# A change to a kernel

A Trainium2 kernel in raw Bass for eight cores. Each change is traced through the code before it is run; then its result is given, and at the end why.

## The inputs

From the reference program:

~~~python
kernel_name = 'mk_recurrent_d1_jaxref_r8_6a5a20'
~~~

The reference program's inputs, by name, type and shape, before any split over the cores:

~~~text
L0_attn_hidden_states: float32 [4, 1024, 256]
L0_attn_Wq: float32 [256, 2048]
L0_attn_bq: float32 [2048]
L0_attn_Wcmp: float32 [256, 1]
L0_attn_bcmp: float32 [1]
L0_attn_Wk: float32 [256, 128]
L0_attn_bk: float32 [128]
L0_attn_Wv: float32 [256, 128]
L0_attn_bv: float32 [128]
L0_attn_Wlk: float32 [256, 2048]
L0_attn_blk: float32 [2048]
L0_attn_Wlv: float32 [256, 2048]
L0_attn_blv: float32 [2048]
L0_attn_qn_w: float32 [128]
L0_attn_kn_w: float32 [128]
L0_attn_Wo: float32 [2048, 256]
L0_attn_bo: float32 [256]
L0_ffn_W1: float32 [1024, 256]
L0_ffn_W2: float32 [256, 1024]
L0_ffn_W3: float32 [1024, 256]
~~~

## The kernel

This version passes the check below. Parts that the changes do not touch are left out, as marked.

~~~python
from contextlib import ExitStack
import concourse.bass as bass
from concourse import mybir
F32, F16, BF16 = mybir.dt.float32, mybir.dt.float16, mybir.dt.bfloat16
ALU, ACT, AX = mybir.AluOpType, mybir.ActivationFunctionType, mybir.AxisListType
B, S, HID, NH, D, FF = 4, 1024, 256, 16, 128, 1024
CORES = 8
PARTS = CORES // B
P = 128
RATIO, TOPK = 4, 8
HALF = D // 4
ROT = 2 * HALF
KC = HID // P
NT = S // P
OWN = S // PARTS
QT = OWN // P
KVR = OWN + P
KT = KVR // P
C = S // RATIO
CT = P // RATIO
# ... lines 21 to 27 left out
FC = FF // P
W = 512
TILES = NH * QT
HG = W // D
# ... lines 32 to 35 left out
RMS_EPS, LN_EPS, DEN_MIN = 1e-6, 1e-5, 1e-9
NEG = -1e30
PICKED = 1e30
FWHT_SCALE = float(FF) ** -0.5
EXP = ACT.Exp
# ... lines 41 to 49 left out
CS, CS_COLS = layout((("ident", P), ("keep", P), ("next", P), ("group", CT), ("had", P), ("natural", C // P * C)))
BF, BF_COLS = layout((("ident", P), ("mask_l", 2 * 2 * P), ("mask_s", MS[QT])))
ET = C // P
# ... lines 53 to 70 left out
PROJ, TURN, VAL, HAD, FFU, DOWN, WOUT = range(7)
HALVES = 2
HW = OWN // HALVES
HT = HW // P
FILL = 5
STEPS = {HAD: (38, 39, 40, 41), DOWN: (50, 54, 57, 60),
# ... lines 77 to 83 left out
def timetable():
    jobs = {m: [] for m in range(START, LAST)}
    for n, (_, _, _, ready) in enumerate(CHAIN):
        for kind, m in ((TURN, ready), (PROJ, ready - AHEAD["project"])):
# ... lines 88 to 94 left out
    for kind, steps in STEPS.items():
        for n, m in enumerate(steps):
            jobs[m].append((kind, n))
    jobs[START] = [(PROJ, 0), (PROJ, 1), (FFU, 0), (FFU, 1), (FFU, 2), (TURN, 0), (TURN, 1), (PROJ, 2), (FFU, 3),
                   (FFU, 4), (TURN, 2), (PROJ, 3), (PROJ, 4), (PROJ, 5)]
    return jobs
JOBS = timetable()
ORDER = [j for m in sorted(JOBS) for j in JOBS[m]]
PLACE = {j: n for n, j in enumerate(ORDER)}
def up_of(n):
    side, r = divmod(n, HALVES * FC // 2)
    return r // (FC // 2), side * (FC // 2) + r % (FC // 2)
def units_at(task, m):
    return [n for n, c in enumerate(CHAIN) if c[3] - AHEAD[task] == m]
def program(nc, x, xown, wqkv, qkb, wo, w1t, w3t, w2t, small, consts, spread, tables, masks, out):
    ctx = ExitStack()
    with ctx:
        def sb(name, shape, dt):
            return ctx.enter_context(nc.sbuf_tensor(name, shape, dt))
        def bank(name):
# ... lines 115 to 121 stand in the diff
        uph, upl = sb("uph", [P, 2, KC, FF // 2], F16), sb("upl", [P, 2, KC, FF // 2], F16)
        xio = stg[0][:, 0:QT * HID].rearrange("p (t h) -> p t h", t=QT)
        f_z = stg[0][:, QT * HID:2 * QT * HID].rearrange("p (t h) -> p t h", t=QT)
        gate = stg[1][:, 0:QT * HID].rearrange("p (t h) -> p t h", t=QT)
        sums = sb("sums", [P, QT, HID], F32)
# ... lines 127 to 135 left out
        xnh, xnl = sb("xnh", [P, KC, KVR], F16), sb("xnl", [P, KC, KVR], F16)
        xqh, xql = sb("xqh", [P, KC, OWN], F16), sb("xql", [P, KC, OWN], F16)
        xqf = sb("xqf", [P, KC, OWN], F32)
        wst = sb("wst", [P, 3, KC, W], F32)
        wch, wcl = sb("wch", [P, 2, 3, KC, W], F16), sb("wcl", [P, 2, 3, KC, W], F16)
        qkb_in = sb("qkb_in", [P, 2, W], F32)
        bvh = sb("bvh", [P, NH], F32)
        qh, ql = sb("qh", [P, 2, HG, P], F16), sb("ql", [P, 2, HG, P], F16)
        kh, kl = sb("kh", [P, HG, KVR], F16), sb("kl", [P, HG, KVR], F16)
        vf = sb("vf", [P, KT, HG, D], F32)
        YB, SB, FB = 5, 2, 4
        y = sb("y", [P, YB, HG, D], F32)
        sq = sb("sq", [P, SB, HG, D], F32)
        ss = sb("ss", [P, FB, HG], F32)
        rk = sb("rk", [P, FB, HG], F32)
        rot1, rot2 = sb("rot1", [P, HG, ROT], F32), sb("rot2", [P, HG, 2, HALF], F32)
# ... lines 152 to 161 stand in the diff
        early, _ = layout((("x", NT * HID), ("dot", 2 * HID), ("bd", NT * CT), ("ent", KC * C), ("lw", RATIO * NT),
                           ("lg", NT), ("gm", NT), ("gs", NT), ("gr", NT), ("spread", RATIO * P)))
# ... lines 164 to 170 stand in the diff
        xrow = scrap("x").rearrange("p (t h) -> p t h", t=NT)
        angles = scrap("tables").rearrange("p (t a d) -> p t a d", t=TAB, a=3)
        c_dot, c_lg = scrap("dot").rearrange("p (b h) -> p b h", b=2), scrap("lg")
# ... lines 174 to 178 left out
        by_tile = "p (e d) -> p e d"
        c_y, c_sq, c_t1, c_t2 = (scrap(n).rearrange(by_tile, e=ET) for n in ("y", "sq", "t1", "t2"))
        c_s, c_r = scrap("s"), scrap("r")
        ckh, ckl = sb("ckh", [P, C], F16), sb("ckl", [P, C], F16)
# ... lines 183 to 195 stand in the diff
        def par(name, rows=slice(0, P)):
            a, b = SM[name]
            return sml[rows, a:b]
        def cst(name, rows=slice(0, P)):
            a, b = CS[name]
            return cs[rows, a:b]
        ident, keep, following = cst("ident"), cst("keep"), cst("next")
        natural = cst("natural").rearrange("p (e c) -> p e c", e=ET)
# ... lines 204 to 209 left out
        SC = [bank("score0"), bank("score1"), bank("score2")]
        T = bank("turn")
        X = bank("context")
        LG, WT = slice(0, RATIO * NT), slice(RATIO * NT, RATIO * NT + NT)
        late_in = sem("late_in")
        consts_in, small_in, tables_in, spread_in, masks_in = (
            sem("consts_in"), sem("small_in"), sem("tables_in"), sem("spread_in"), sem("masks_in"))
        x_in = [sem("x_in0"), sem("x_in1")]
        w_in = [sem("wq_in"), sem("wk_in"), sem("wv_in")]
        b_in = [sem("bq_in"), sem("bk_in")]
# ... lines 220 to 227 stand in the diff
        ln_stats, ln_aggr, ln_log, ln_rstd, xn_rows = (
            sem("ln_stats"), sem("ln_aggr"), sem("ln_log"), sem("ln_rstd"), sem("xn_rows"))
        xt_done, xth_done, xtl_done = sem("xt_done"), sem("xth_done"), sem("xtl_done")
        xqt_done, xqh_done, xqf_done, xql_done = sem("xqt_done"), sem("xqh_done"), sem("xqf_done"), sem("xql_done")
        lg_done, lt_done, c_step, lw_sub, lw_exp, lw_done, wt_done, bd_done, ent_done, ent_copied = (
            sem("lg_done"), sem("lt_done"), sem("c_step"), sem("lw_sub"), sem("lw_exp"), sem("lw_done"),
            sem("wt_done"), sem("bd_done"), sem("ent_done"), sem("ent_copied"))
        cv_rows, cv_turned, cv_done = sem("cv_rows"), sem("cv_turned"), sem("cv_done")
        ckv_done, ck_sq, ck_log, ck_rstd, ck_step, ck_turned, ckh_done, comp_done = (
            sem("ckv_done"), sem("ck_sq"), sem("ck_log"), sem("ck_rstd"), sem("ck_step"), sem("ck_turned"),
            sem("ckh_done"), sem("comp_done"))
        w_hi = [sem("wq_hi"), sem("wk_hi"), sem("wv_hi")]
        w_lo = [sem("wq_lo"), sem("wk_lo"), sem("wv_lo")]
        proj_done, biased, squared, summed = sem("proj_done"), sem("biased"), sem("squared"), sem("summed")
        fac_log, fac_done, q_negated = sem("fac_log"), sem("fac_done"), sem("q_negated")
        rot_parts, rotated, k_scaled = sem("rot_parts"), sem("rotated"), sem("k_scaled")
        hi_done, lo_done, v_done = sem("hi_done"), sem("lo_done"), sem("v_done")
        scores_done, top8_done, locmax_done, max_done, exp_done = (
            sem("scores_done"), sem("top8_done"), sem("locmax_done"), sem("max_done"),
            sem("exp_done"))
        sum_sel, den_done, sel_done, p_ready, turned, pt_ready, pv_done, ctx_done = (
            sem("sum_sel"), sem("den_done"), sem("sel_done"), sem("p_ready"), sem("turned"), sem("pt_ready"),
            sem("pv_done"), sem("ctx_done"))
        th_done, gate_done, hid_done = sem("th_done"), sem("gate_done"), sem("hid_done")
# ... lines 252 to 254 left out
        def bank_of(kind, n):
            return J[PLACE[kind, n] % len(J)]
# ... lines 257 to 267 left out
        QUERY_BANK = (SC[2], X)
# ... lines 269 to 336 left out
        def _(pool):
# ... lines 338 to 341 left out
            def rotate(n):
# ... lines 343 to 347 left out
                of = y[:, n % YB, :, :]
# ... lines 349 to 360 left out
            def k_scale(n):
                pool.wait_ge(fac_done, n + 1)
                pool.wait_ge(rotated, n + 1)
                to = y[:, n % YB, :, :]
                pool.tensor_tensor(to, to, per_head(rk[:, n % FB, :]), ALU.mult).then_inc(k_scaled, 1)
            def scale(m):
                q, g, t, h = split_tile(m)
                if q and SEEN[t] < CHUNKS[t] * P:
                    pool.wait_ge(turned, m - HG + 1)
                    pool.memset(prob[:, h, SEEN[t]:CHUNKS[t] * P], 0.0)
                pool.wait_ge(sel_done, m + 1)
                by_itself(pool)
                pool.tensor_scalar(prob[:, h, C:W], prob[:, h, C:W], rden[:, h, 1:2], 1.0,
                                   ALU.mult, ALU.mult).then_inc(p_ready, 1)
            def up_low(s):
                n, k = divmod(s, KC)
                pool.wait_ge(up_hi, s + 1)
                pool.tensor_tensor(upl[:, n, k, :], (w1f, w3f)[n][:, k, FF // 2:FF], uph[:, n, k, :],
                                   ALU.subtract).then_inc(up_lo, 1)
            def output_low(g):
                pool.wait_ge(wo_hi, g + 1)
                heads = slice(g * HG, g * HG + HG)
                pool.tensor_tensor(wo_halves[g][:, 1, :, :], wof[:, heads, :], wo_halves[g][:, 0, :, :],
                                   ALU.subtract).then_inc(wo_lo, 1)
            def context_low(q):
                pool.wait_ge(ctx_hi, q + 1)
                if q >= 2:
# ... lines 388 to 393 stand in the diff
                pool.wait_ge(s_done, (NG - 2) * QT + t + 1)
                pool.tensor_tensor(sums[:, t, :], sums[:, t, :], gate[:, t, :], ALU.mult).then_inc(z_done, 1)
                pool.wait_ge(z_done, t + 1)
                pool.tensor_tensor(xio[:, t, :], xio[:, t, :], sums[:, t, :], ALU.add).then_inc(base_done, 1)
            def hadamard_stage(n, minus):
                src, dst = stg[n % 2], stg[1 - n % 2]
                r = (1 << n) * HID
# ... lines 401 to 406 left out
                if minus:
                    pool.tensor_tensor(o[:, :, 1, :], a[:, :, 0, :], a[:, :, 1, :], ALU.subtract).then_inc(had_step, 1)
                else:
                    pool.tensor_tensor(o[:, :, 0, :], a[:, :, 0, :], a[:, :, 1, :], ALU.add).then_inc(had_step, 1)
            def rope_tables(first, of, count, w, ws, done):
                at = slice(first, first + count)
# ... lines 413 to 416 left out
                cos = angles[:, of:of + count, 0:1, :].broadcast_to(four)
                pool.tensor_tensor(tabc[:, at, 0:ROT].rearrange("p t (a d) -> p t a d", a=2), cos, by_row(w),
                                   ALU.mult).then_inc(done, 1)
                pool.tensor_tensor(tabs[:, at, :].rearrange("p t (a d) -> p t a d", a=2), angles[:, of:of + count, 1:3, :],
                                   by_row(ws), ALU.mult).then_inc(done, 1)
            pool.memset(eps_c[:, 0:1], LN_EPS)
            pool.memset(eps_c[:, 1:2], RMS_EPS)
            pool.memset(eps_c[:, 2:3], RMS_EPS * D).then_inc(set_done, 1)
# ... lines 425 to 430 stand in the diff
            pool.wait_ge(small_in, 16)
            rope_tables(TAB_K, 0, KT + ET, "kw", "kws", tabk_ready)
            rotate(0)
            rotate(1)
            k_scale(0)
            k_scale(1)
# ... lines 437 to 448 stand in the diff
                for n in units_at("scale", m):
                    if CHAIN[n][0] == KEY:
                        k_scale(n)
                for n in units_at("rotate", m):
                    rotate(n)
                for (a, k), at in SPLIT_HI.items():
# ... lines 455 to 460 stand in the diff
                    output_low(WO_STEPS.index(m))
                if m in CONTEXT_STEPS:
                    context_low(CONTEXT_STEPS[m])
                if m in BUTTERFLY_STEPS:
                    hadamard_stage(*divmod(BUTTERFLY_STEPS.index(m), 2))
                if m in BASE_STEPS:
                    base(BASE_STEPS.index(m))
        @block.scalar
        def _(act):
            def weights_high(g, a, k):
                act.wait_ge(w_in[a], 16 * (g + 1))
                if g >= 2:
                    last = PLACE[VAL, (g - 1) * KT - 1] if a == 2 else PLACE[PROJ, UNIT[(QRY, KEY)[a], g - 2, (QT - 1, KT - 1)[a]]]
                    act.wait_ge(proj_done, last + 1)
                act.activation(wch[:, g % 2, a, k, :], wst[:, a, k, :], ACT.Copy).then_inc(w_hi[a], 1)
# ... lines 476 to 481 left out
            def v_rows(n):
                act.wait_ge(proj_done, PLACE[VAL, n] + 1)
                g, j = divmod(n, KT)
# ... lines 485 to 491 stand in the diff
                if kind == QRY:
                    at = (g * QT + t) % QB
                    first, to = nrq[:, at, :], rq[:, at, :]
                    act.activation(first, ss[:, n % FB, :], ACT.Ln, bias=eps_c[:, 2:3]).then_inc(fac_log, 1)
                else:
                    first = to = rk[:, n % FB, :]
                    act.activation(first, ss[:, n % FB, :], ACT.Ln, bias=eps_c[:, 1:2], scale=1.0 / D).then_inc(fac_log, 1)
                act.wait_ge(fac_log, n + 1)
                act.activation(to, first, EXP, scale=-0.5).then_inc(fac_done, 1)
            def q_negate(n):
                _, g, t, _ = CHAIN[n]
                at = (g * QT + t) % QB
                act.wait_ge(fac_done, n + 1)
                act.activation(nrq[:, at, :], rq[:, at, :], ACT.Copy, scale=-1.0).then_inc(q_negated, 1)
            def high(n):
                kind, g, j, _ = CHAIN[n]
                act.wait_ge(proj_done, PLACE[TURN, n] + 1)
                if kind == QRY:
# ... lines 510 to 512 left out
                    to = qh[:, q % 2, :, :]
                else:
                    if g:
                        act.wait_ge(scores_done, keys_before(g, j))
                    to = kh[:, :, j * P:j * P + P]
                of = bank_of(TURN, n)[:, :].rearrange("p (h d) -> p h d", h=HG)
                if kind == QRY:
                    act.activation(to, of, ACT.Copy, scale=plain_w[:, 0:1]).then_inc(hi_done, 1)
                else:
                    act.activation(to, of, ACT.Copy).then_inc(hi_done, 1)
            def exps(m):
                (q, g, t, h), i = split_tile(m), m % 2
                ns = sparse_cols(t)
# ... lines 526 to 533 stand in the diff
                act.wait_ge(sel_done, m + 1)
                act.activation(prob[:, h, 0:ns], prob[:, h, 0:ns], ACT.Copy,
                               scale=rden[:, h, 0:1]).then_inc(psc_ready, 1)
            def up_high(s):
                n, k = divmod(s, KC)
                act.wait_ge(stage_in[n], 16)
# ... lines 540 to 545 stand in the diff
            def context_high(q):
                act.wait_ge(ctx_done, q + 1)
                if q >= 2:
                    act.wait_ge(proj_done, PLACE[WOUT, q - 2] + 1)
                act.activation(ctx_h[:, q % 2, :, :], ctx_f[:, :, :], ACT.Copy).then_inc(ctx_hi, 1)
# ... lines 551 to 558 stand in the diff
                act.wait_ge(logistic_step, steps[0] + 1)
                act.activation(to, to, ACT.Ln, bias=ones_f[:, 0:1]).then_inc(logistic_step, 1)
                act.wait_ge(logistic_step, steps[0] + 2)
                act.activation(to, to, EXP, scale=-1.0).then_inc(done, 1)
                steps[0] += 2
            def hidden_gate(n):
                place = PLACE[FFU, n]
                act.wait_ge(proj_done, place + 1)
                if n >= 2:
                    act.wait_ge(gate_done, n - 1)
                logistic(f_th[:, n % 2, :], bank_of(FFU, n)[:, 0:HW], 1.0, th_done)
            def output_gate(t):
                place = PLACE[DOWN, t]
                act.wait_ge(proj_done, place + 1)
                if t:
                    act.wait_ge(y_done, t)
                logistic(f_g[:, :], bank_of(DOWN, t)[:, 0:HID], FWHT_SCALE, fth_done)
# ... lines 576 to 588 left out
            def rows_high(n):
                of, k, cols = key_rows_bank(n)
# ... lines 591 to 598 left out
            def block_exp():
                act.wait_ge(lw_sub, 1)
                act.activation(c_lw[:, :, :], c_lw[:, :, :], EXP).then_inc(lw_exp, 1)
            def copy_entries():
                act.wait_ge(ent_done, 2)
                act.activation(c_ent[:, :, :].rearrange("p k c -> p (k c)"), SC[2][:, :],
                               ACT.Copy).then_inc(ent_copied, 1)
# ... lines 606 to 608 left out
            def compressed_norms():
                act.wait_ge(ck_step, 2)
                act.activation(c_r[:, :], c_s[:, :], ACT.Ln, bias=eps_c[:, 1:2], scale=1.0 / D).then_inc(ck_log, 1)
                act.wait_ge(ck_log, 1)
                act.activation(c_r[:, :], c_r[:, :], EXP, scale=-0.5).then_inc(ck_rstd, 1)
            def compressed_high():
                act.wait_ge(ck_turned, 1)
                act.activation(ckh[:, :], T[:, 0:C], ACT.Copy).then_inc(ckh_done, 1)
# ... lines 617 to 623 stand in the diff
            act.wait_ge(set_done, 2)
            act.preload_act_table_set(LOG_EXP)
            norm_factors(0)
# ... lines 627 to 641 left out
            factors(1)
            hidden_gate(1)
            hidden_gate(2)
# ... lines 645 to 653 stand in the diff
            compressed_norms()
            factors(2)
            q_negate(2)
# ... lines 657 to 660 left out
            act.wait_ge(plain_done, 1)
            high(2)
            squares(3)
# ... lines 664 to 669 stand in the diff
                    scale(m - LAG_SCALE)
                if 0 <= m - LAG_EXP < TILES:
                    exps(m - LAG_EXP)
                if m in CONTEXT_STEPS:
# ... lines 674 to 679 stand in the diff
                    for g in range(NG):
                        if g and m == g * QT * HG + at:
                            weights_high(g, a, k)
                for kind, n in JOBS[m]:
                    if kind == VAL:
                        v_rows(n)
                    elif kind == TURN:
                        high(n)
                    elif kind in (HAD, FFU, DOWN):
                        {HAD: hadamard_rows, FFU: hidden_gate, DOWN: output_gate}[kind](n)
# ... lines 690 to 699 left out
        def _(dve):
# ... lines 701 to 712 left out
            def low(n):
# ... lines 714 to 720 left out
                of = bank_of(TURN, n)[:, :].rearrange("p (h d) -> p h d", h=HG)
# ... lines 722 to 736 left out
            def context(q):
# ... lines 738 to 744 left out
                dve.tensor_tensor(ctx_f[:, :, :], X[:, :].rearrange("p (h s) -> p h s", h=HG),
                                  per_head(bvh[:, g * HG:g * HG + HG]), ALU.add).then_inc(ctx_done, 1)
            def top8(m):
                (q, g, t, h), i = split_tile(m), m % 2
                ns = sparse_cols(t)
# ... lines 750 to 755 stand in the diff
                                         1.0, -3.0e38, ALU.add, ALU.max, st[:, i, 8:9]).then_inc(locmax_done, 1)
            def mark(m):
# ... lines 758 to 760 left out
                by_itself(dve)
                dve.match_replace(marked[:, i, 0:ns], st[:, i, 0:TOPK], SC[m % 3][:, 0:ns], PICKED)
# ... lines 763 to 783 stand in the diff
                    dve.bn_stats(lns[:, t, :], xrow[:, t, :]).then_inc(ln_stats, 1)
                dve.wait_ge(ln_stats, sum(len(g) for g in GROUPS[:n + 1]))
# ... lines 786 to 788 left out
            def normalise_rows(n):
                dve.wait_ge(ln_rstd, n + 1)
                for t in GROUPS[n]:
                    dve.tensor_scalar(xrow[:, t, :], xrow[:, t, :], lnm[:, t, 0:1], lnr[:, t:t + 1], ALU.subtract,
                                      ALU.mult).then_inc(xn_rows, 1)
            def rows_low(n):
                of, k, cols = key_rows_bank(n)
                dve.wait_ge(xth_done, n + 1)
                dve.tensor_tensor(xnl[:, k, cols], of, xnh[:, k, cols], ALU.subtract).then_inc(xtl_done, 1)
            def queries_low(k):
                dve.wait_ge(xqf_done, k + 1)
                dve.tensor_tensor(xql[:, k, :], QUERY_BANK[k][:, :], xqh[:, k, :], ALU.subtract).then_inc(xql_done, 1)
# ... lines 801 to 835 left out
            def compressed_rows():
                dve.wait_ge(ckv_done, 1)
                dve.wait_ge(late_in, 32)
                rows = SC[0][:, :].rearrange("p (e d) -> p e d", e=ET)
# ... lines 840 to 842 left out
            def rotate_entries():
# ... lines 844 to 846 left out
                dve.tensor_tensor(c_t1[:, :, :], c_y[:, :, 0:ROT], tabc[:, TAB_E:TAB_E + ET, :],
                                  ALU.mult).then_inc(ck_step, 1)
                pairs = "p e (a d) -> p e a d"
                halves = c_y[:, :, 0:ROT].rearrange(pairs, a=2)
                dve.tensor_tensor(c_t2[:, :, :].rearrange(pairs, a=2), halves[:, :, ::-1, :],
                                  tabs[:, TAB_E:TAB_E + ET, :].rearrange(pairs, a=2), ALU.mult).then_inc(ck_step, 1)
# ... lines 853 to 856 left out
                dve.tensor_tensor(c_y[:, :, :], c_y[:, :, :], per_head(c_r[:, :], ET), ALU.mult).then_inc(ck_step, 1)
            def compressed_low():
                dve.wait_ge(ckh_done, 1)
                dve.tensor_tensor(ckl[:, :], T[:, 0:C], ckh[:, :], ALU.subtract).then_inc(comp_done, 1)
            def hidden(n):
                bank_ = bank_of(FFU, n)
                dve.wait_ge(th_done, n + 1)
                if n:
                    dve.wait_ge(hid_done, n)
# ... lines 866 to 872 stand in the diff
                                         ALU.mult).then_inc(y_done, 1)
            def attention_sum(n):
                g, t = divmod(n, QT)
                dve.wait_ge(proj_done, PLACE[WOUT, n] + 1)
                if g:
                    dve.wait_ge(s_done, n - QT + 1)
                before = sums[:, t, :] if g else par("bo")
                dve.tensor_tensor(sums[:, t, :], bank_of(WOUT, n)[:, 0:HID], before, ALU.add).then_inc(s_done, 1)
            def last_share(t):
                n = (NG - 1) * QT + t
                dve.wait_ge(proj_done, PLACE[WOUT, n] + 1)
                dve.wait_ge(y_done, t + 1)
                dve.tensor_tensor(f_z[:, t, :], bank_of(WOUT, n)[:, 0:HID], gate[:, t, :], ALU.mult).then_inc(s_done, 1)
# ... lines 886 to 923 left out
            for m in range(LAST):
# ... lines 925 to 940 left out
                for kind, n in JOBS[m]:
                    if kind == PROJ:
# ... lines 943 to 950 stand in the diff
                        if n < (NG - 1) * QT:
                            attention_sum(n)
# ... lines 953 to 962 left out
        def _(pe):
            def split_product(out_, lhs, rhs, start, stop):
                pairs = ((lhs[0], rhs[0]), (lhs[0], rhs[1]), (lhs[1], rhs[0]))
                for n, (l, r) in enumerate(pairs):
                    ins = pe.matmul(out_, l, r, start=start and n == 0, stop=stop and n == 2)
                return ins
            def project(n):
                kind, g, j, _ = CHAIN[n]
                bank_ = turn_of(PROJ, n)
# ... lines 972 to 978 left out
                rows = slice(j * P, j * P + P)
                for k in range(KC):
                    ins = split_product(bank_[:, :], (xh[:, k, rows], xl[:, k, rows]),
                                        (wch[:, g % 2, a, k, :], wcl[:, g % 2, a, k, :]), k == 0, k == KC - 1)
                ins.then_inc(proj_done, 1)
            def project_values(n):
                g, j = divmod(n, KT)
                bank_ = turn_of(VAL, n)
                pe.wait_ge(w_lo[2], KC * (g + 1))
                rows = slice(j * P, j * P + P)
                for k in range(KC):
                    ins = split_product(bank_[:, :], (xnh[:, k, rows], xnl[:, k, rows]),
                                        (wch[:, g % 2, 2, k, :], wcl[:, g % 2, 2, k, :]), k == 0, k == KC - 1)
                ins.then_inc(proj_done, 1)
            def turn_heads(n):
                kind, g, j, _ = CHAIN[n]
                bank_ = turn_of(TURN, n)
# ... lines 996 to 999 left out
                for h in range(HG):
                    ins = pe.matmul(bank_[:, h * P:h * P + P], y[:, n % YB, h, :], ident, start=(h == 0),
                                    stop=(h == HG - 1), is_transpose=True)
                ins.then_inc(proj_done, 1)
            def scores(m):
# ... lines 1005 to 1011 left out
                to = SC[m % 3]
# ... lines 1013 to 1016 left out
            def turn(m):
# ... lines 1018 to 1020 left out
                to = turned_bank(m)
# ... lines 1022 to 1024 left out
                for n, b in enumerate(blocks):
                    ins = pe.matmul(to[:, n * P:n * P + P], prob[:, h, b * P:b * P + P], ident, start=(n == 0),
                                    stop=(n == len(blocks) - 1), is_transpose=True)
                ins.then_inc(turned, 1)
            def values(m):
# ... lines 1030 to 1037 left out
                to = context_of(q, h)
                jobs = [cvf[:, n, :] for n in range(CHUNKS[t])] + [vf[:, t, h, :], vf[:, t + 1, h, :]]
                for n, v in enumerate(jobs):
                    cols = slice(n * P, n * P + P)
                    ins = pe.matmul(to[:, h * P:h * P + P], v, pt[:, i, cols], start=(n == 0),
                                    stop=(n == len(jobs) - 1))
                ins.then_inc(pv_done, 1)
            def key_rows():
                pe.wait_ge(xn_rows, len(GROUPS[0]))
                for k in range(KC):
                    for r in range(W // P):
                        ins = pe.transpose(SC[k][:, r * P:r * P + P], xrow[:, KS0 + r, k * P:k * P + P], ident)
                    ins.then_inc(xt_done, 1)
                for k in range(KC):
                    ins = pe.transpose(T[:, k * P:k * P + P], xrow[:, NT - 1, k * P:k * P + P], ident)
                ins.then_inc(xt_done, 1)
            def query_rows():
                for k in range(KC):
                    for p in range(QT):
                        to = QUERY_BANK[k][:, p * P:p * P + P]
                        pe.matmul(to, xrow[:, KS0 + p, k * P:k * P + P], keep, start=True, stop=False)
                        ins = pe.matmul(to, xrow[:, KS0 + p + 1, k * P:k * P + P], following, start=False, stop=True)
                    ins.then_inc(xqt_done, 1)
            def turn_logits():
# ... lines 1062 to 1064 left out
                for r in range(RATIO):
                    ins = pe.matmul(X[0:CT, r * NT:r * NT + NT], cs[:, CS["ident"][0] + r:CS["ident"][1]:RATIO],
                                    c_lg[:, :], start=True, stop=True)
                ins.then_inc(lt_done, 1)
            def weights_by_row():
                pe.wait_ge(spread_in, 16)
                pe.wait_ge(lw_done, 1)
                for r in range(RATIO):
                    ins = pe.matmul(X[:, WT], c_spread[:, r * P:r * P + P], c_lw[:, r, :], start=(r == 0),
                                    stop=(r == RATIO - 1))
                ins.then_inc(wt_done, 1)
            def entries(tiles):
                pe.wait_ge(bd_done, 1)
                for t in tiles:
                    for k in range(KC):
                        a = k * C + t * CT
                        ins = pe.matmul(SC[2][:, a:a + CT], xrow[:, t, k * P:k * P + P], c_bd[:, t, :], start=True,
                                        stop=True)
                ins.then_inc(ent_done, 1)
            def compressed_rows():
                pe.wait_ge(ent_copied, 1)
                pe.wait_ge(late_in, 32)
                for e in range(ET):
                    for k in range(KC):
                        ins = pe.matmul(SC[0][:, e * 2 * D:(e + 1) * 2 * D], c_ent[:, k, e * P:e * P + P], wkv[:, k, :],
                                        start=(k == 0), stop=(k == KC - 1))
                ins.then_inc(ckv_done, 1)
            def turn_compressed():
                pe.wait_ge(ck_step, 6)
                for e in range(ET):
                    ins = pe.matmul(T[:, 0:C], c_y[:, e, :], natural[:, e, :], start=(e == 0), stop=(e == ET - 1))
                ins.then_inc(ck_turned, 1)
            def order_values():
                pe.wait_ge(cv_rows, 1)
                for to in range(ET):
                    for e in range(ET):
                        ins = pe.matmul(X[:, to * P:to * P + P], natural[:, e, to * P:to * P + P], c_cv[:, e, :],
# ... lines 1102 to 1111 left out
            def hadamard(n):
                bank_ = turn_of(HAD, n)
# ... lines 1114 to 1116 left out
            def up(n):
                half, j = up_of(n)
                bank_ = turn_of(FFU, n)
# ... lines 1120 to 1123 left out
                hcol = slice(j * P, j * P + P)
                rows = slice(half * HW, half * HW + HW)
                if j >= FC // 2:
                    hcol = slice((j - FC // 2) * P, (j - FC // 2) * P + P)
                    pe.wait_ge(up_lo, 2 * KC)
                    for i in range(2):
                        for k in range(KC):
                            ins = split_product(bank_[:, i * HW:i * HW + HW], (uph[:, i, k, hcol], upl[:, i, k, hcol]),
                                                (xqh[:, k, rows], xql[:, k, rows]), k == 0, k == KC - 1)
                    ins.then_inc(proj_done, 1)
                    return
                for i, w in enumerate((w1f, w3f)):
                    for k in range(KC):
                        ins = pe.matmul(bank_[:, i * HW:i * HW + HW], w[:, k, hcol], xqf[:, k, rows], start=(k == 0),
                                        stop=(k == KC - 1))
                ins.then_inc(proj_done, 1)
# ... lines 1140 to 1149 stand in the diff
                if q < QUADS - 1:
                    pe.wait_ge(ctx_lo, q + 1)
                if q == QUADS - 1:
                    pe.wait_ge(ctx_done, q + 1)
                    heads_out(q, bank_, 0, HG - 1)
                    pe.wait_ge(ctx_done, q + 2)
                    heads_out(q, bank_, HG - 1, HG).then_inc(proj_done, 1)
# ... lines 1157 to 1159 left out
                heads_out(q, bank_, 0, HG).then_inc(proj_done, 1)
            def heads_out(q, bank_, first, last):
                for h in range(first, last):
                    if q == QUADS - 1:
                        ins = pe.matmul(bank_[:, 0:HID], ctx_f[:, h, :], wof[:, q // QT * HG + h, :], start=(h == 0),
# ... lines 1165 to 1167 left out
                    ins = split_product(bank_[:, 0:HID], (ctx_h[:, q % 2, h, :], ctx_l[:, q % 2, h, :]),
# ... lines 1169 to 1263 left out
def kernel(**inputs):
# ... lines 1265 to 1269 left out
    rows = lambda w: np.ascontiguousarray(w.reshape(-1, P, w.shape[1]).transpose(1, 0, 2).reshape(P, -1))
# ... lines 1271 to 1288 left out
    hidden = a("hidden_states")
    maps = []
    for core in range(CORES):
        b, part = divmod(core, PARTS)
        consts, spread, tables, masks = shape_constants(part)
        by_tile = hidden[b].reshape(NT, P, HID)
# ... lines 1295 to 1303 left out
    for core in range(CORES):
# ... lines 1305 to 1307 left out
~~~

## The check

Each version is built for the chip and then run in the instruction-level simulator with its race detector on. The run must end, and the outputs must be finite and agree with the reference within bounds. A version can fail by a data race, a semaphore race, a deadlock, NaN or inf, wrong values, a read of memory that it has not written, or a refusal by the build. The simulator fills memory that was never written with NaN and refuses most reads of bytes that still belong to an earlier tile. The race detector takes semaphore waits and drains, with what follows from them, as order. Queue order serves between TensorE's matmuls and transposes, except in the row-tile case below; on another engine it does not order a compute instruction's write after an earlier compute instruction's read, whatever the distance. It also counts as data races, when nothing orders them, two engines on one PSUM bank and 32-partition quadrant, reads included; two matmuls from different row tiles of one tiling mode into one bank and quadrant; and two Pool instructions in which different Q7 cores both read or both write the same 16 partitions, the cores being counted from each operand's start partition. A wait on an engine's compute instruction covers its earlier compute instructions. Most reads of SBUF or PSUM bytes last written under another tensor's name are refused, padding included.

## Change 1, to the kernel above

~~~diff
--- before.py
+++ after.py
@@ -115,7 +115,9 @@
             return ctx.enter_context(nc.psum_tensor(name, [P, W], F32))
         def sem(name):
             return ctx.enter_context(nc.semaphore(name))
-        w2f = sb("w2f", [P, FC, HID], F32)
+        w2s = sb("w2s", [P, FC * HID], F32)
+        w2h, w2l = (w2s[:, n * FC * HID // 2:(n + 1) * FC * HID // 2].bitcast(F16).rearrange("p (f d) -> p f d", f=FC)
+                    for n in range(2))
         wof = sb("wof", [P, NH, HID], F32)
         stg = [sb("stage0", [P, KC * FF], F32), sb("stage1", [P, KC * FF], F32)]
         w1f, w3f = (stg[n][:, :].rearrange("p (k f) -> p k f", k=KC) for n in range(2))
@@ -152,10 +154,10 @@
         QB = 3
         rq, nrq = sb("rq", [P, QB, HG], F32), sb("nrq", [P, QB, HG], F32)
         ctx_f = sb("ctx_f", [P, HG, P], F32)
-        wo_first = sb("wo_first", [P, HG * HID], F32)
+        wo_first = xqf[:, :, :].rearrange("p k s -> p (k s)")
         ctx_h, ctx_l = (sml[:, n * W:n * W + W].bitcast(F16).rearrange("p (b h s) -> p b h s", b=2, h=HG) for n in range(2))
         def output_halves(g):
-            of = wof[:, (g - 1) * HG:g * HG, :].rearrange("p h d -> p (h d)") if g else wo_first[:, :]
+            of = wof[:, (g - 1) * HG:g * HG, :].rearrange("p h d -> p (h d)") if g else wo_first
             return of.bitcast(F16).rearrange("p (n h d) -> p n h d", n=2, h=HG)
         wo_halves = [output_halves(g) for g in range(NG)]
         lns, lnm, lnr = sb("lns", [P, NT, 6], F32), sb("lnm", [P, NT, 2], F32), sb("lnr", [P, NT], F32)
@@ -164,7 +166,7 @@
         early_wof = wof[:, :, :].rearrange("p h d -> p (h d)")
         also, _ = layout((("tables", (KT + ET + QT) * 3 * HALF), ("y", C), ("sq", C), ("t1", ET * ROT), ("t2", ET * ROT), ("r", ET),
                           ("s", ET)))
-        early_w2f = w2f[:, :, :].rearrange("p f d -> p (f d)")
+        early_w2f = w2s[:, :]
         def scrap(name, rows=P):
             where, parts = (early_wof, early) if name in early else (early_w2f, also)
             return where[0:rows, parts[name][0]:parts[name][1]]
@@ -183,13 +185,16 @@
         cvf = sb("cvf", [P, C // P, D], F32)
         sloc = sb("sloc", [P, 2, 2 * P], F32)
         marked = sb("marked", [P, 2, C], F32)
-        st = sb("st", [P, 2, 10], F32)
-        nm = sb("nm", [P, 2, 2], F32)
-        den, rden = sb("den", [P, 2, 2], F32), sb("rden", [P, 4, 2], F32)
+        st = sb("st", [P, 2, 16], F32)
+        nm = sb("nm", [P, 2, 9], F32)
+        den, rden = sb("den", [P, 2, 2, 2], F32), sb("rden", [P, 4, 2], F32)
+        larger = sb("larger", [P, 2, 2], F32)
         prob = sb("prob", [P, 4, W], F32)
         pt = sb("pt", [P, 2, W], F32)
-        hid = sb("hid", [P, HALVES * FC, HW], F32)
-        c_cv = hid[:, HALVES * FC - 1, :].rearrange(by_tile, e=ET)
+        hidh, hidl = sb("hidh", [P, HALVES * FC, HW], F16), sb("hidl", [P, HALVES * FC, HW], F16)
+        HB = 3
+        c_cv = sums[:, 0, :].rearrange(by_tile, e=ET)
+        hidf = sb("hidf", [P, HB, HW], F32)
         f_th = sb("f_th", [P, 2, HW], F32)
         f_g = sb("f_g", [P, HID], F32)
         f_a = f_g
@@ -220,8 +225,10 @@
         w2_in, wo_in, xr_in, o_out = sem("w2_in"), sem("wo_in"), sem("xr_in"), sem("o_out")
         stage_in = [sem("stage_in%d" % i) for i in range(2)]
         set_done, tabk_ready, tabq_ready = sem("set_done"), sem("tabk_ready"), sem("tabq_ready")
+        small_set = sem("small_set")
         had_step, had_done = sem("had_step"), sem("had_done")
         up_hi, up_lo = sem("up_hi"), sem("up_lo")
+        hid_hi, hid_lo, w2_hi = sem("hid_hi"), sem("hid_lo"), sem("w2_hi")
         plain_one, plain_done = sem("plain_one"), sem("plain_done")
         bv_done = sem("bv_done")
         wo_hi, wo_lo, ctx_hi, ctx_lo = sem("wo_hi"), sem("wo_lo"), sem("ctx_hi"), sem("ctx_lo")
@@ -388,6 +395,11 @@
                     pool.wait_ge(proj_done, PLACE[WOUT, q - 2] + 1)
                 pool.tensor_tensor(ctx_l[:, q % 2, :, :], ctx_f[:, :, :], ctx_h[:, q % 2, :, :],
                                    ALU.subtract).then_inc(ctx_lo, 1)
+            def hidden_low(n):
+                half, j = up_of(n)
+                pool.wait_ge(hid_hi, n + 1)
+                pool.tensor_tensor(hidl[:, half * FC + j, :], hidf[:, n % HB, :], hidh[:, half * FC + j, :],
+                                   ALU.subtract).then_inc(hid_lo, 1)
             def base(t):
                 pool.wait_ge(y_done, t + 1)
                 pool.wait_ge(xr_in, 16)
@@ -425,6 +437,8 @@
             pool.memset(ones_f[:, :], 1.0).then_inc(set_done, 1)
             pool.memset(plain_w[0:ROT, :], 1.0).then_inc(plain_one, 1)
             pool.memset(prob[:, :, :], 0.0).then_inc(set_done, 1)
+            pool.memset(st[:, :, :], 0.0).then_inc(small_set, 1)
+            pool.memset(den[:, :, :, :], DEN_MIN).then_inc(small_set, 1)
             for k in range(KC):
                 weights_low(0, 1, k)
             pool.wait_ge(tables_in, 16)
@@ -437,12 +451,16 @@
             for k in range(KC):
                 weights_low(0, 0, k)
             rope_tables(TAB_Q, TAB_Q, QT, "qw", "qws", tabq_ready)
+            for n in range(3):
+                hidden_low(n)
             rotate(2)
+            hidden_low(3)
             rotate(3)
             k_scale(3)
             rotate(4)
             for k in range(KC):
                 weights_low(0, 2, k)
+            hidden_low(4)
             for m in range(LAST):
                 if 0 <= m - LAG_SCALE < TILES:
                     scale(m - LAG_SCALE)
@@ -455,6 +473,8 @@
                     for g in range(NG):
                         if g and m == g * QT * HG + at + 1:
                             weights_low(g, a, k)
+                if m - 1 in STEPS[FFU]:
+                    hidden_low(STEPS[FFU].index(m - 1))
                 if m in UP_STEPS:
                     up_low(UP_STEPS.index(m))
                 if m in WO_STEPS:
@@ -485,7 +505,7 @@
                 if g:
                     act.wait_ge(pv_done, keys_before(g, j))
                 act.activation(vf[:, j, :, :].rearrange("p h d -> p (h d)"), bank_of(VAL, n)[:, :],
-                               ACT.Copy).then_inc(v_done, 1)
+                               ACT.Copy, scale=0.5).then_inc(v_done, 1)
             def factors(n):
                 kind, g, t, _ = CHAIN[n]
                 act.wait_ge(summed, n + 1)
@@ -526,8 +546,8 @@
                 act.wait_ge(max_done, m + 1)
                 act.activation(SC[m % 3][:, 0:ns], SC[m % 3][:, 0:ns], EXP, bias=nm[:, i, 0:1],
                                scale=rq[:, q % QB, h:h + 1])
-                act.activation(prob[:, h, C:W], sloc[:, i, :], EXP, bias=nm[:, i, 1:2],
-                               scale=rq[:, q % QB, h:h + 1], accum_out=den[:, i, 1:2]).then_inc(exp_done, 1)
+                act.activation(prob[:, h, C:W], sloc[:, i, :], EXP, bias=nm[:, i, 4:5],
+                               scale=rq[:, q % QB, h:h + 1], accum_out=den[:, i, 1, 0:1]).then_inc(exp_done, 1)
             def scale(m):
                 q, g, t, h = split_tile(m)
                 ns = sparse_cols(t)
@@ -540,6 +560,8 @@
                 act.activation(uph[:, n, k, :], (w1f, w3f)[n][:, k, FF // 2:FF], ACT.Copy).then_inc(up_hi, 1)
             def output_high(g):
                 act.wait_ge(wo_in, 16)
+                if g == 0:
+                    act.wait_ge(proj_done, PLACE[FFU, HALVES * FC // 2 - 1] + 1)
                 if g:
                     act.wait_ge(wo_lo, g)
                 act.activation(wo_halves[g][:, 0, :, :], wof[:, g * HG:g * HG + HG, :], ACT.Copy).then_inc(wo_hi, 1)
@@ -551,8 +573,12 @@
             def hadamard_rows(n):
                 place = PLACE[HAD, n]
                 act.wait_ge(proj_done, place + 1)
-                act.activation(w2f[:, 2 * n:2 * n + 2, :].rearrange("p a b -> p (a b)"), bank_of(HAD, n)[:, :],
-                               ACT.Copy).then_inc(had_done, 1)
+                act.activation(w2h[:, 2 * n:2 * n + 2, :].rearrange("p a b -> p (a b)"), bank_of(HAD, n)[:, :],
+                               ACT.Copy).then_inc(w2_hi, 1)
+            def hidden_high(n):
+                half, j = up_of(n)
+                act.wait_ge(hid_done, n + 1)
+                act.activation(hidh[:, half * FC + j, :], hidf[:, n % HB, :], ACT.Copy).then_inc(hid_hi, 1)
             steps = [0]
             def logistic(to, of, scale, done):
                 act.activation(to, of, EXP, scale=-scale).then_inc(logistic_step, 1)
@@ -617,7 +643,7 @@
             def compressed_values():
                 act.wait_ge(cv_turned, 1)
                 act.activation(cvf[:, :, :], X[:, 0:C].rearrange("p (e d) -> p e d", e=ET),
-                               ACT.Copy).then_inc(cv_done, 1)
+                               ACT.Copy, scale=0.5).then_inc(cv_done, 1)
             def plain_weights():
                 rows = slice(ROT, D)
                 act.activation(plain_w[rows, :], par("qwt", rows), ACT.Copy, scale=par("kwt", rows)).then_inc(plain_done, 1)
@@ -645,9 +671,12 @@
             act.wait_ge(late_in, 32)
             act.activation(bvh[:, :], par("bvt"), ACT.Copy, scale=0.5).then_inc(bv_done, 1)
             plain_weights()
+            hidden_high(0)
+            hidden_high(1)
             copy_entries()
             high(0)
             high(1)
+            hidden_high(2)
             squares(2)
             compressed_squares()
             hidden_gate(3)
@@ -664,6 +693,8 @@
             for k in range(KC):
                 weights_high(0, 2, k)
             factors(3)
+            hidden_high(3)
+            hidden_high(4)
             squares(4)
             for m in range(LAST):
                 if 0 <= m - LAG_SCALE < TILES:
@@ -674,6 +705,8 @@
                     context_high(CONTEXT_STEPS[m])
                 for n in units_at("factor", m):
                     factors(n)
+                if m - 1 in STEPS[FFU]:
+                    hidden_high(STEPS[FFU].index(m - 1))
                 if m in UP_STEPS:
                     up_high(UP_STEPS.index(m))
                 for (a, k), at in SPLIT_HI.items():
@@ -750,6 +783,8 @@
                 dve.wait_ge(scores_done, m + 1)
                 if h == 0:
                     dve.wait_ge(q_negated, q + 1)
+                if m == 0:
+                    dve.wait_ge(small_set, 2)
                 by_itself(dve)
                 dve.max(st[:, i, 0:TOPK], SC[m % 3][:, 0:ns]).then_inc(top8_done, 1)
                 dve.tensor_tensor_reduce(sloc[:, i, :], SC[m % 3][:, C:W], mask_l[:, int(t == 2), :],
@@ -763,21 +798,23 @@
             def shift(m):
                 (q, _, _, h), i = split_tile(m), m % 2
                 dve.wait_ge(locmax_done, m + 1)
-                dve.tensor_scalar(nm[:, i, :], st[:, i, 0:9:8], 0.1 * NEG, nrq[:, q % QB, h:h + 1], ALU.max,
+                two_threes = st[:, i, :].rearrange("p (a b) -> p a b", a=2)[:, :, 0:3]
+                three_twos = nm[:, i, :].rearrange("p (a b) -> p a b", a=3)[:, :, 0:2]
+                dve.tensor_scalar(three_twos, two_threes, 0.1 * NEG, nrq[:, q % QB, h:h + 1], ALU.max,
                                   ALU.mult).then_inc(max_done, 1)
             def select(m):
                 (_, _, t, h), i = split_tile(m), m % 2
                 ns = sparse_cols(t)
                 dve.wait_ge(exp_done, m + 1)
                 dve.scalar_tensor_tensor(prob[:, h, 0:ns], marked[:, i, 0:ns], 0.5 * PICKED, SC[m % 3][:, 0:ns],
-                                         ALU.is_ge, ALU.mult, accum_out=den[:, i, 0:1]).then_inc(sum_sel, 1)
+                                         ALU.is_ge, ALU.mult, accum_out=den[:, i, 0, 0:1]).then_inc(sum_sel, 1)
             def guard(m):
                 i = m % 2
                 dve.wait_ge(sum_sel, m + 1)
-                dve.tensor_scalar(den[:, i, :], den[:, i, :], DEN_MIN, 2.0, ALU.max, ALU.mult).then_inc(den_done, 1)
+                dve.tensor_reduce(larger[:, i, :], den[:, i, :, :], AX.X, ALU.max).then_inc(den_done, 1)
             def factors(m):
                 dve.wait_ge(den_done, m + 1)
-                dve.reciprocal(rden[:, m % HG, :], den[:, m % 2, :]).then_inc(sel_done, 1)
+                dve.reciprocal(rden[:, m % HG, :], larger[:, m % 2, :]).then_inc(sel_done, 1)
             def row_statistics(n):
                 dve.wait_ge(x_in[n], 16)
                 for t in GROUPS[n]:
@@ -866,7 +903,14 @@
                 dve.tensor_tensor(f_a[:, :], f_th[:, n % 2, :], bank_[:, 0:HW], ALU.mult).then_inc(gate_done, 1)
                 dve.wait_ge(gate_done, n + 1)
                 half, j = up_of(n)
-                dve.tensor_tensor(hid[:, half * FC + j, :], f_a[:, :], bank_[:, HW:2 * HW], ALU.mult).then_inc(hid_done, 1)
+                if n >= HB:
+                    dve.wait_ge(hid_lo, n - HB + 1)
+                dve.tensor_tensor(hidf[:, n % HB, :], f_a[:, :], bank_[:, HW:2 * HW], ALU.mult).then_inc(hid_done, 1)
+            def hadamard_low(n):
+                dve.wait_ge(w2_hi, n + 1)
+                rows = slice(2 * n, 2 * n + 2)
+                dve.tensor_tensor(w2l[:, rows, :].rearrange("p a b -> p (a b)"), bank_of(HAD, n)[:, :],
+                                  w2h[:, rows, :].rearrange("p a b -> p (a b)"), ALU.subtract).then_inc(had_done, 1)
             def gating(t):
                 dve.wait_ge(fth_done, t + 1)
                 dve.scalar_tensor_tensor(gate[:, t, :], bank_of(DOWN, t)[:, 0:HID], FWHT_SCALE, f_g[:, :], ALU.mult,
@@ -943,8 +987,8 @@
                         add_bias(n)
                     elif kind == TURN:
                         low(n)
-                    elif kind in (FFU, DOWN):
-                        {FFU: hidden, DOWN: gating}[kind](n)
+                    elif kind in (HAD, FFU, DOWN):
+                        {HAD: hadamard_low, FFU: hidden, DOWN: gating}[kind](n)
                     elif kind == WOUT:
                         if n == QUADS - 1:
                             last_context(HG - 1, HG)
@@ -1140,10 +1184,12 @@
             def down(t):
                 bank_ = turn_of(DOWN, t)
                 rows = slice(t % HT * P, t % HT * P + P)
-                pe.wait_ge(hid_done, HALVES * FC)
+                pe.wait_ge(hid_lo, HALVES * FC)
                 pe.wait_ge(had_done, KC * FF // W)
                 for j in range(FC):
-                    ins = pe.matmul(bank_[:, 0:HID], hid[:, t // HT * FC + j, rows], w2f[:, j, :], start=(j == 0), stop=(j == FC - 1))
+                    to = t // HT * FC + j
+                    ins = split_product(bank_[:, 0:HID], (hidh[:, to, rows], hidl[:, to, rows]), (w2h[:, j, :], w2l[:, j, :]),
+                                        j == 0, j == FC - 1)
                 ins.then_inc(proj_done, 1)
             def attention_out(q):
                 bank_ = turn_of(WOUT, q)
~~~

### Trace

1. Hunks in diff order.
- `w2f` becomes `w2s` [P,2048] F32 with F16 views `w2h`, `w2l`.
- `wo_first` becomes a view of `xqf`.
- `early_w2f` points at `w2s`.
- `st` grows to 16 columns and `nm` to 9, `den` becomes [P,2,2,2], and `larger` is new.
- `hid` becomes F16 `hidh`/`hidl` plus an `hidf` ring of 3, and `c_cv` moves to `sums[:, 0, :]`.
- Semaphores `small_set`, `hid_hi`, `hid_lo`, `w2_hi` are new.
- Pool gains `hidden_low` and two memsets. ACT gains `hidden_high`, and its HAD copy goes to `w2h`.
- `vf` and `cvf` are scaled by 0.5.
- The second exp uses `nm` column 4 and `den[:, i, 1, 0:1]`.
- `output_high(0)` waits for an FFU.
- DVE: `top8` waits `small_set`, and `shift`, `select`, `guard`, `factors`, `hidden` change. `hadamard_low` is new and dispatched for HAD.
- PE `down` uses `split_product` and waits `hid_lo`.

2. Sizes. FC=8 and HID=256, so each half of `w2s` is 1024 F32 columns, or 2048 F16 = 8×256, and the views fit. `xqf` has 2×512=1024 F32 per partition; `wo_first` needed 4×256=1024. `c_cv` needs 2×128=256, and `sums[:, 0, :]` has 256. Space: removed 16384+4096 bytes; added 8192+8192+3072 and under 200 bytes of small tiles. The total shrinks.

3. Is `w2s` still used as scrap when the split weights land? Tables take 11×96=1056 columns, then y, sq and the rest. HAD 0 now writes F32 columns 0..255 from ACT and 1024..1279 from DVE, over tables and y. The scrap is finished in the prologue, and HAD jobs come at m=38..41. ACT waits `proj_done` for that place. DVE waits `w2_hi`, so it inherits ACT's order and ACT's own earlier scrap accesses. PE's earlier read of `c_y` is behind the same `proj_done`. Pool's table reads reach DVE through `w2_hi`, behind ACT's wait on `proj_done`.

4. HAD bank: can ACT and DVE meet on one PSUM bank and quadrant? ACT's copy increments `w2_hi`, and DVE starts at `w2_hi` n+1, so the two reads are apart. The old release `had_done` now comes from DVE, the last reader. The count stays four, and `down` waits `KC * FF // W` = 4. PE sees `w2h` through DVE's wait. The bank's next writer waits in `turn_of`, whose lines are left out, but `had_done` still means bank free.

5. Hidden ring. For n=0,1,2 the slots 0,1,2 have no wait. n=3 waits `hid_lo` 1, n=4 waits 2, n=15 waits 13. `hid_lo` k follows Pool's wait on `hid_hi` k, so both readers of slot (k-1)%3 are done before reuse. `down` waits `hid_lo` 16 and gets `hidh` through `hid_hi`. `f_a` is untouched.

6. Does the prologue lock? ACT's `hidden_high(0)` and `(1)` follow gates 1 and 2. `hidden_high(2)` follows `high(1)`. Pool runs `hidden_low(0..2)` before `rotate(2)`. `high(1)` needs TURN 1, which needs `rotate(1)` and `k_scale(1)`, both already past on Pool. `hidden_low(3)` needs `hidden_high(3)`, behind `high(2)` and `factors(3)`. TURN 2 needs `rotate(2)`, already issued; PROJ 3 and `squares(3)` need nothing of `rotate(3)`. FFU 3 and 4 sit before TURN 2 on PE, and `hidden(4)` wants only `hid_lo` 2. `k_scale(3)` needs `factors(3)`, ahead of the stall point on ACT. No cycle shows. The DVE prologue order is left out.

7. Loop indices: `if m - 1 in STEPS[FFU]` must give 5..15. `jobs[m].append((kind, n))` makes the index equal n, and START is then overwritten, so the first five entries plausibly stand at START. A START of -1 would repeat index 0 at m=0, and two FFUs in one step would drop one. The tuple and START are left out, so this stays a risk and not a finding. With distinct steps, high and low run one step after `hidden`, and a following `hidden` is at least three units away from its slot's readers.

8. `xqf` reuse. `up_of(7)` gives side 0, j=3; FFU 8 is the first with j≥4. So FFU 0..7 alone read `xqf`, and `PLACE[FFU, HALVES * FC // 2 - 1] + 1` covers FFU 7. Could ACT hold up FFU 7 itself? That takes WO_STEPS[0] before FFU 7's step; both are left out. The tensor name is the same for writer and reader, and Pool's half waits `wo_hi`.

9. `shift`. Input offsets of `st` are 0,1,2,8,9,10; output offsets of `nm` are 0,1,3,4,6,7. The first goes to 0, and the fourth, `st[8]`, goes to 4. ACT reads 0 and 4. Columns 9 and 10 come from Pool's memset, so nothing unwritten is read. Shapes differ (2×3 against 3×2) with six elements each. The Trainium skill's page on VectorE modes names even against odd outer dims, which rules out 2-port mode; an engine operand is only steps and counts. Whether the builder compares shapes is not stated.

10. `small_set`: two Pool increments, and DVE waits 2 before the first write to `st`. ACT's first write to `den` follows `max_done`, so it inherits the memset order.

11. `guard` takes max over (den, DEN_MIN) for both rows. The second column is never overwritten. `larger[i]` is rewritten by `guard(m+2)` after its wait on `sum_sel` m+3, whose producer `select(m+2)` comes after `factors(m)` on DVE if the loop order holds; a wait covers earlier instructions. ACT's write of `den` for m+2 follows `max_done`, after `guard(m)`.

12. Values. Before, rden was 1/(2·max(den, min)); now it is 1/max, and `vf`, `cvf` carry 0.5. `bvh` is already 0.5 of the bias and is added after the product, where local weights used to sum to one half; now weight 1 × v/2 gives the same, and bias is unchanged. `down` drops only low×low, about 2^-22 relative.

13. `c_cv` in `sums`: PE reads it in `order_values`. DVE's `attention_sum(0)` writes it after `proj_done` for WOUT 0, a later PE instruction. That line closes it.

14. Weighing: every printed line closes. What remains is hidden step tables (steps 7 and 8) and the unequal shapes of step 9. The riskiest new access is the `xqf` overwrite, closed by the wait on FFU 7. Forecast: the version should pass; a deadlock from the step tables would be the next likeliest result.

Verdict before the run: it passes the check (chance of passing: 75 in 100).

### Result

The version failed with a data race.

~~~text
RaceCondition: Single-core race (core 0)
WRITE(hidf) without proper synchronization with prior op READ(hidf) which is Pool instruction #50, but this WRITE is only synchronized with Pool instructions through #45.
Prior Instruction I-208 :  PL TensorTensor wait:S[hid_hi]>=1 out=[dt.float16@hidl_set:[[4096, 128], [1, 256]]] in=[dt.float32@hidf_set:[[768, 128], [1, 256]], dt.float16@hidh_set:[[4096, 128], [1, 256]]] op=AluOpType.subtract  update:S[hid_lo]++1
Current Instruction I-2428 : DVE TensorTensor wait:S[hid_lo]>=4 out=[dt.float32@hidf_set:[[768, 128], [1, 256]]] in=[dt.float32@f_g_set:[[256, 128], [1, 256]], dt.float32@proj0_set+256:[[512, 128], [1, 256]]] op=AluOpType.mult  update:S[hid_done]++1
~~~

## Trying a fix

Step 7 named it. The wait `hid_lo` 4 is `hidden(6)` and already covers the prologue's `hidden_low(0)`; Pool #50, waiting `hid_hi` 1, is therefore its repeat at `m == 0`, beyond #45. `START` is likely -1. `hidden_high` repeats too. Both loops need job indices, without `START`.

~~~diff
--- before.py
+++ after.py
@@ -474,6 +474,7 @@
                         if g and m == g * QT * HG + at + 1:
                             weights_low(g, a, k)
-                if m - 1 in STEPS[FFU]:
-                    hidden_low(STEPS[FFU].index(m - 1))
+                for kind, n in JOBS[m - 1] if m else ():
+                    if kind == FFU:
+                        hidden_low(n)
                 if m in UP_STEPS:
                     up_low(UP_STEPS.index(m))
@@ -706,6 +707,7 @@
                 for n in units_at("factor", m):
                     factors(n)
-                if m - 1 in STEPS[FFU]:
-                    hidden_high(STEPS[FFU].index(m - 1))
+                for kind, n in JOBS[m - 1] if m else ():
+                    if kind == FFU:
+                        hidden_high(n)
                 if m in UP_STEPS:
                     up_high(UP_STEPS.index(m))
~~~

Units 0 to 4 run only in the prologue and 5 to 15 one step after their job, so `hid_hi` and `hid_lo` each end at 16 and count k again means unit k-1. Row 0 of `hidh` and `hidl` is no longer overwritten. No storage is added. The remaining risk is a fault behind this one: the `xqf` reuse, or wrong values from the 2×3 against 3×2 `shift`. A pass is the likelier result. Chance of passing: 80 in 100.

The patched version passed the check.

The pass confirms that dropping the calls at `m == 0` removes the race; no run printed `START`, so -1 stays inferred, and the patched version was not run on a chip. The patch cures the fault, adds no wait and gives up no part of the change. "Both loops need job indices" is too strong: with distinct steps, excluding `m == 0` is enough. Neither hunk was tested alone.

## Why change 1 failed

The deciding rule is that a wait covers only instructions up to the one that supplies its count; it comes from the message and the stated check. The prologue's copy of unit 0 supplies the first `hid_lo` count, and the repeat supplies the sixth. Before the change, `hid` had a row of its own for each unit, and no printed line looked up `m - 1` in `STEPS`.

A chip would be harmed too (not run). The repeated `hidden_high(0)` follows `hidden_high(3)`, which waited `hid_done` 4, so slot 0 no longer holds unit 0. `hidh` and then `hidl` of unit 0 are overwritten with another unit's data. The extra counts also let `hid_lo` reach 16 after only fifteen distinct units.

The trace in hindsight. Step 7 reached the place and set it aside as "a risk and not a finding". The printed code decides nearly all of it. `for m in range(LAST)` reads `JOBS[m]` from m=0, while `jobs` runs over `range(START, LAST)`. A START above 0 has no key for m=0, and a START of 0 would run the prologue's jobs again in the loop, so START is negative. FFU 0 to 4 appear in `jobs[START]`, and must stand at START in the steps tuple to be placed once. A single prologue step just before 0 would make it -1, and the late Pool instruction of the message, which waits `hid_hi` 1, agrees with that.

Step 5 is false as a result: "`hid_lo` k follows Pool's wait on `hid_hi` k" gives the intended unit's readers only through k=5, and at k=4 it already misses the repeat's read of slot 0. Count 6 is the repeat, and later counts run one behind in units, so the n=15 wait for 13 and `down`'s wait for 16 each cover one unit too few. The weighing in step 14, "every printed line closes", did not follow from step 7.

To carry over. When a loop gains work keyed on the previous step (`m - 1 in STEPS[...]`), run the first trip with the prologue's step value, and check that each unit is handled once, since one repeat shifts every later count of its semaphore.
